# A change to a kernel

A Trainium2 kernel in raw Bass. Each change is traced through the code before it is run; then its result is given, and at the end why.

## The inputs

From the reference program:

~~~python
kernel_name = 'mk_flamingo_gated_d1_seqx_r4_794a13'
~~~

The reference program's inputs, by name, type and shape:

~~~text
x: float32 [2, 1024, 256]
ctx_768: float32 [2, 77, 192]
mask_BxS2_bk0: bool [2, 77]
g_xattn: float32 [1]
g_ffn: float32 [1]
L0_xattn_W_q: float32 [256, 512]
L0_xattn_W_k: float32 [192, 512]
L0_xattn_W_v: float32 [192, 512]
L0_xattn_W_o: float32 [512, 256]
L0_xattn_b_o: float32 [256]
L0_ffn_fast_b: float32 [16, 16]
L0_ffn_w_fc: float32 [1024, 256]
L0_ffn_w_proj: float32 [256, 1024]
L0_ffn_u: float32 [1024, 16]
L0_ffn_v: float32 [16, 256]
L0_ffn_gate: float32 []
~~~

## The kernel

This version passes the check below. Parts that the changes do not touch are left out, as marked.

~~~python
from contextlib import ExitStack
import concourse.bass as bass
from concourse import mybir
ALU = mybir.AluOpType
ACT = mybir.ActivationFunctionType
AX = mybir.AxisListType
F32 = mybir.dt.float32
F32R = mybir.dt.float32r
BF16 = mybir.dt.bfloat16
U8 = mybir.dt.uint8
P = 128
LN_EPS = 1e-5
SCALE_FLOOR = 1e-5
MASKED = -3.38e38
def block_kernel(nc, x, context, mask, g_xattn, g_ffn, w_q, w_k, w_v, w_o, b_o, fast_b, w_fc, w_proj,
                 u, v, gate, out):
    B, SEQ, D = x.shape
    J, C = context.shape[1:]
    INNER = w_q.shape[1]
    DH = 64
    HEADS = INNER // DH
    HID = w_fc.shape[0]
    RANK = u.shape[1]
    TT = 4
    TOK = TT * P
    NS = B * SEQ // TOK
    SPB = SEQ // TOK
    GROUPS = 4
    GP = P // GROUPS
    KD = D // P
    KI = INNER // P
    KH = HID // P
    HJ = HEADS * J
    HALF = HJ // 2
    BJ = B * J
    KC = (HJ + P - 1) // P
    CH = C // 2
    LASTROWS = HJ - (KC - 1) * P
    ATTN_SCALE = DH ** -0.5
    RING = 4
    ctx = ExitStack()
    with ctx:
        def sb(name, shape, dt=F32):
            return ctx.enter_context(nc.sbuf_tensor(name, shape, dt))
        def sem(name):
            return ctx.enter_context(nc.semaphore(name))
        with ExitStack() as passing:
            def early(name, shape, dt=F32):
                return passing.enter_context(nc.sbuf_tensor(name, shape, dt))
            wq_sb = early("wq_sb", [P, KD, INNER])
            wk_sb = early("wk_sb", [CH, 2, INNER])
            wv_sb = early("wv_sb", [CH, 2, INNER])
            wo_sb = early("wo_sb", [P, KI, D])
            wqT = early("wqT", [P, KI, D])
            kT = early("kT", [P, HEADS, BJ])
            vT = early("vT", [P, B, KI, 2 * P])
        pT_hi = sb("pT_hi", [P, KC, TOK], F32R)
        pT_lo = sb("pT_lo", [P, KC, TOK], F32R)
# ... lines 59 to 77 left out
        bo_row = sb("bo_row", [P, D])
        u_sb = sb("u_sb", [P, KH, RANK])
        v_sb = sb("v_sb", [RANK, D])
        fb_sb = sb("fb_sb", [RANK, RANK])
        gates = sb("gates", [P, 3])
        mask_row = sb("mask_row", [1, B, J], U8)
        ident = sb("ident", [P, P])
        ident_bf = sb("ident_bf", [P, P], BF16)
        ones = sb("ones", [P, P])
        ones_bf = sb("ones_bf", [P, P], BF16)
# ... lines 88 to 98 left out
        inv_scale1 = sb("inv_scale1", [P, KH])
        select = sb("select", [RANK, GROUPS, GP])
        fbT = sb("fbT", [RANK, P])
        bvT = sb("bvT", [P, KD, P], F32R)
        uT = sb("uT", [P, KH, P], F32R)
# ... lines 104 to 124 left out
        ps_s = ctx.enter_context(nc.psum_tensor("ps_s", [P, 2, 512], F32))
        ps_t = ctx.enter_context(nc.psum_tensor("ps_t", [P, 2, 512], F32))
        ps_h = ctx.enter_context(nc.psum_tensor("ps_h", [P, 2, 512], F32))
        ps_o = ctx.enter_context(nc.psum_tensor("ps_o", [P, 2, 512], F32))
        banks = [ps_s[:, 0], ps_s[:, 1], ps_t[:, 0], ps_t[:, 1], ps_h[:, 0], ps_h[:, 1], ps_o[:, 0], ps_o[:, 1]]
        x_in = [sem(f"x_in{s}") for s in range(NS)]
        ctx_in, wq_in, wk_in, wv_in, wo_in, bo_in, mask_in = map(
            sem, ("ctx_in", "wq_in", "wk_in", "wv_in", "wo_in", "bo_in", "mask_in"))
        wfc_in, wproj_in, lowrank_in, gates_in, out_stored = map(
            sem, ("wfc_in", "wproj_in", "lowrank_in", "gates_in", "out_stored"))
        ident_ready, pads_ready, consts_ready, ident_bf_ready, tanh_ready, mask_ready = map(
            sem, ("ident_ready", "pads_ready", "consts_ready", "ident_bf_ready", "tanh_ready", "mask_ready"))
        ctxT_filled, ctxT_ready, wqT_filled, wqT_ready = map(sem, ("ctxT_filled", "ctxT_ready", "wqT_filled", "wqT_ready"))
        k_filled, k_ready, v_filled, v_ready = map(sem, ("k_filled", "k_ready", "v_filled", "v_ready"))
        a_filled, a_hi_done, a_lo_done, vo_filled, vo_hi_done, vo_lo_done = map(
            sem, ("a_filled", "a_hi_done", "a_lo_done", "vo_filled", "vo_hi_done", "vo_lo_done"))
        scale1_done, abs2_done, scale2_done, below1_done, below2_done, above2_done, tern1_done, tern2_ready, tern2_half_ready, diag2_ready = map(
            sem, ("scale1_done", "abs2_done", "scale2_done", "below1_done", "below2_done", "above2_done", "tern1_done", "tern2_ready", "tern2_half_ready",
                  "diag2_ready"))
        u_ready, uT_filled, uT_hi_done, uT_ready, select_ready, bank0_filled, fbT_ready = map(
            sem, ("u_ready", "uT_filled", "uT_hi_done", "uT_ready", "select_ready", "bank0_filled", "fbT_ready"))
        bvT_filled, bvT_hi_done, bvT_ready, w1T_filled, w1T_ready, w2T_filled, w2T_ready = map(
            sem, ("bvT_filled", "bvT_hi_done", "bvT_ready", "w1T_filled", "w1T_ready", "w2T_filled", "w2T_ready"))
# ... lines 148 to 163 left out
        PER_S = KC + 2 * KD
        assert KC == TT + 1
        def probs_fill(i, c):
            return KD + PER_S * i + c
        def ln1_fill(i, k):
            return KD + PER_S * i + KC + k
        def ln2_fill(i, k, last):
            return KD + PER_S * i + KC + k + (0 if last else KD)
        def probs_views(c, to):
            if c < TT:
                return ps_t[:, c % 2].rearrange("p (k n) -> p k n", k=KC - 1), to[:, 0:KC - 1, P * c:P * c + P]
            return ps_t[0:LASTROWS, c % 2], to[0:LASTROWS, c]
        LN2_PARTS = (slice(0, TT - 1), slice(TT - 1, TT))
        A_BANKS = (7, 0, 1, 4, 5, 6, 7, 0)
        VO_BANKS = (2, 3, 4, 5, 4)
        SCORES0 = (ps_s, ps_o, ps_s, ps_o)
        POOL_SQUARES = (0, 1, 2, 4, 5, 6, 7)
        ACT_SQUARES = (3,)
        def squares_before(f, m):
            return len(POOL_SQUARES) * f + POOL_SQUARES.index(m)
        def batch(i):
            return i // SPB
        ATTN_OUT = (ps_s[:, 0], ps_s[:, 1], ps_o[:, 1], ps_s[:, 0])
        FFN_OUT = (ps_o[:, 0], ps_s[:, 1], ps_o[:, 0], ps_o[:, 1])
        FIRST_OUT = (ps_o[:, 0], ps_o[:, 1], ps_o[:, 0], ps_o[:, 1])
        LAST_Z = ps_s[:, 0]
        LAST_H = (ps_h[:, 0], ps_h[:, 1], ps_s[:, 1], ps_s[:, 0], ps_t[:, 0], ps_t[:, 1], ps_h[:, 0], ps_h[:, 1])
        LAST_DVE_RELUS = (1, 4)
        def wait_last_relu(engine, m):
            if m in LAST_DVE_RELUS:
                engine.wait_ge(dve_relu_done, LAST_DVE_RELUS.index(m) + 1)
            else:
                before = sum(n < m for n in LAST_DVE_RELUS)
                engine.wait_ge(relu_done, KH * (NS - 1) + m - before + 1)
        LAST_Y = (ps_o[:, 0], ps_o[:, 1], ps_s[:, 1], ps_s[:, 0])
        block = ctx.enter_context(nc.Block())
        @block.sync
        def _(sp):
            sp.dma_start(ctx_sb[0:J], context.rearrange("b j c -> j b c")).then_inc(ctx_in, 16)
            sp.dma_start(wk_sb[:], w_k.rearrange("(k p) n -> p k n", p=CH)).then_inc(wk_in, 16)
            sp.dma_start(wq_sb[:], w_q.rearrange("(k p) n -> p k n", p=P)).then_inc(wq_in, 16)
            sp.dma_start(x_sb[:, 0].rearrange("p t d -> p (t d)"), x_dram[0]).then_inc(x_in[0], 16)
            sp.dma_start(wv_sb[:], w_v.rearrange("(k p) n -> p k n", p=CH)).then_inc(wv_in, 16)
            sp.dma_start(mask_row[:], mask.rearrange("(a b) j -> a b j", a=1)).then_inc(mask_in, 16)
            sp.dma_start(wfc_sb[:], w_fc.rearrange("(p t) d -> p t d", t=KH)).then_inc(wfc_in, 16)
            for n, g in enumerate((g_xattn, g_ffn, gate)):
                sp.dma_start(gates[:, n:n + 1],
                             g.rearrange("(a b) -> a b", a=1).to_broadcast([P, 1])).then_inc(gates_in, 16)
            sp.wait_ge(pads_ready, 1)
            sp.dma_start(bo_row[0:1, :], b_o.rearrange("(a d) -> a d", a=1)).then_inc(bo_in, 16)
# ... lines 214 to 218 left out
            for s in range(1, NS):
                sp.dma_start(x_sb[:, s].rearrange("p t d -> p (t d)"), x_dram[s]).then_inc(x_in[s], 16)
            with sp.Fori(0, NS - 1) as s:
                sp.wait_ge(y_added, TT * s + TT)
# ... lines 223 to 228 left out
        def _(pool):
            pool.memset(ident[:], 0.0).then_inc(consts_ready, 1)
            pool.wait_ge(consts_ready, 1)
            pool.affine_select(out=ident[:], in_=ident[:], compare_op=ALU.not_equal, fill=1.0, base=0,
                               pattern=[[-1, P]], channel_multiplier=1).then_inc(ident_ready, 1)
            pool.memset(bo_row[:], 0.0).then_inc(pads_ready, 1)
# ... lines 235 to 244 left out
            def rstd1_step(i):
                pool.wait_ge(ln1_var, i + 1)
                pool.tensor_tensor(rstd1[:], var1[:], minus_half[:], ALU.pow).then_inc(ln1_rstd, 1)
            def rstd2_step(i, part):
                pool.wait_ge(ln2_var, 2 * i + part + 1)
                tiles = LN2_PARTS[part]
                pool.tensor_tensor(rstd2[:, tiles], var2[:, tiles], minus_half[:, tiles], ALU.pow).then_inc(ln2_rstd, 1)
            def normalise(i, t):
                pool.wait_ge(inv_done, TT * i + t + 1)
                p3 = probs[:, t].rearrange("p (h j) -> p h j", h=HEADS)
                pool.tensor_tensor(p3, p3, inv_sum[:, t].unsqueeze(2).to_broadcast([P, HEADS, J]),
                                   ALU.mult).then_inc(p_ready, 1)
            def square_step(f, m, head=False):
                pool.wait_ge(relu_done, KH * f + m + 1)
                if not (head and m < RING):
                    pool.wait_ge(r2_lo_done, KH * f + m - RING + 1)
                pool.tensor_tensor(square[:, m % RING], relu[:, m % RING], relu[:, m % RING],
                                   ALU.mult).then_inc(square_done, 1)
            def add_step(f, t):
                pool.wait_ge(y_scaled_done, TT * f + t + 1)
                pool.tensor_tensor(x_sb[:, f, t], y_scaled[:, t % 2], x_sb[:, f, t], ALU.add).then_inc(y_added, 1)
# ... lines 266 to 272 left out
            def below1_step(t):
                pool.wait_ge(scale1_done, 3)
                pool.tensor_scalar(below1[:, t], wfc_sb[:, t], scale1[:, t, 2:3], None, ALU.is_lt).then_inc(below1_done, 1)
            def below2_step(k):
                pool.wait_ge(scale2_done, 2)
                pool.tensor_scalar(below2[:, k], wproj_sb[:, k], scale2[:, k, 2:3], None, ALU.is_lt).then_inc(below2_done, 1)
            def above2_step(k):
                pool.tensor_scalar(above2[:], wproj_sb[:, k], scale2[:, k, 1:2], None, ALU.is_gt).then_inc(above2_done, 1)
            def ternary2_step(k):
                pool.wait_ge(below2_done, k + 1)
                pool.wait_ge(above2_done, k + 1)
                pool.tensor_tensor(tern2[:, k], above2[:], below2[:, k], ALU.subtract).then_inc(tern2_ready, 1)
# ... lines 285 to 298 left out
            def both(i, last=False, head=False):
# ... lines 300 to 308 left out
                square_step(f, 6)
                if not last:
                    rstd1_step(i + 1)
                square_step(f, 7)
# ... lines 313 to 327 left out
        def _(act):
            def split_hi(f, k, to):
                act.wait_ge(t_filled, f + 1)
                act.activation(to, k, ACT.Identity).then_inc(t_hi_done, 1)
            def split_ln(fill, to):
                for k in range(KD):
                    split_hi(fill(k), ps_t[:, (1 + k) % 2], to[:, k])
            def split_probs(i, c):
                split_hi(probs_fill(i, c), *probs_views(c, pT_hi))
            def exp_heads(t):
                act.wait_ge(max_done, t + 1)
                for h in range(HEADS):
                    half, g = divmod(h, HEADS // 2)
                    last = act.activation(probs[:, t, h * J:(h + 1) * J], SCORES0[t][:, half, g * J:(g + 1) * J], ACT.Exp,
                                          bias=neg_max[:, t, h:h + 1], accum_out=row_sum[:, t, h:h + 1])
                last.then_inc(exp_done, 1)
            def exp_step(i, t):
                act.wait_ge(shifted, TT * (i - 1) + t + 1)
                act.activation(probs[:, t], probs[:, t], ACT.Exp).then_inc(exp_done, 1)
            def relu_step(f, m, head=False):
                act.wait_ge(h_filled, KH * f + m + 1)
                if m - RING in POOL_SQUARES:
                    act.wait_ge(square_done, squares_before(f, m - RING) + 1)
                elif m < RING and m + RING in POOL_SQUARES and not head:
                    act.wait_ge(square_done, squares_before(f - 1, m + RING) + 1)
                act.activation(relu[:, m % RING], ps_h[:, m % 2], ACT.Relu, scale=scale1[:, m, 0:1]).then_inc(relu_done, 1)
            def normalise_xn(i):
                act.wait_ge(shift1_done, i)
                for t in range(TT):
                    last = act.activation(xn[:, t], x_sb[:, i, t], ACT.Identity, bias=shift1[:, t:t + 1],
                                          scale=rstd1[:, t:t + 1])
                last.then_inc(xn_ready, 1)
            def z_hi(f, to=ps_h[:, 1]):
                act.wait_ge(z_filled, f + 1)
                act.activation(z[:], to[:], ACT.Identity).then_inc(z_hi_done, 1)
            def square_full(f, m, head=False):
                act.wait_ge(relu_done, KH * f + m + 1)
                if not (head and m < RING):
                    act.wait_ge(r2_lo_done, KH * f + m - RING + 1)
                act.activation(square[:, m % RING], relu[:, m % RING], ACT.Square).then_inc(act_square_done, 1)
            def square_hi(f, m):
                act.wait_ge(relu_done, KH * f + m + 1)
                act.activation(r2_hi[:, m], relu[:, m % RING], ACT.Square).then_inc(r2_hi_done, 1)
# ... lines 371 to 376 left out
            def key_step(n):
                act.wait_ge(k_filled, n + 1)
                ps = banks[5 + n].rearrange("p (c n) -> p c n", c=2)[:, :, 0:BJ]
                to = kT[:, 4 * n:4 * n + 4].rearrange("p (c e) n -> p c e n", e=2)
                for e in range(2):
                    rows = slice(DH * e, DH * e + DH)
                    last = act.activation(to[rows, :, e], ps[rows], ACT.Identity, scale=ATTN_SCALE)
                last.then_inc(k_ready, 1)
# ... lines 385 to 389 left out
            key_step(1)
            for n in range(KD * KI):
                c, m = divmod(n, KD)
                act.wait_ge(a_filled, n + 1)
# ... lines 394 to 412 left out
            def vo_step(n):
                act.wait_ge(vo_filled, n + 1)
                act.activation(vo_hi[:, 2 * n:2 * n + 2], banks[VO_BANKS[n]].rearrange("p (k d) -> p k d", k=2),
                               ACT.Identity, scale=tanh_g[:, 0:1]).then_inc(vo_hi_done, 1)
# ... lines 417 to 424 left out
            act.wait_ge(bank0_filled, 1)
            act.activation(fbT[:], banks[0][0:RANK, 0:P], ACT.Identity).then_inc(fbT_ready, 1)
            vo_step(3)
            vo_step(4)
# ... lines 429 to 434 left out
            def w1_step(k):
                act.wait_ge(w1T_filled, k + 1)
                act.activation(w1T[:, k], ps_o[:, k].bitcast(BF16).rearrange("p (t n) -> p t n", t=KH),
                               ACT.Identity).then_inc(w1T_ready, 1)
            def uT_step(n):
                act.wait_ge(uT_filled, n + 1)
                act.activation(uT[:, 4 * n:4 * n + 4], banks[4 + n].rearrange("p (t n) -> p t n", t=4),
                               ACT.Identity).then_inc(uT_hi_done, 1)
# ... lines 443 to 451 left out
            def w2_step(n):
                act.wait_ge(w2T_filled, n + 1)
                act.activation(w2T[:, 4 * n:4 * n + 4], ps_o[:, n].bitcast(BF16).rearrange("p (t d) -> p t d", t=4),
                               ACT.Identity).then_inc(w2T_ready, 1)
            def both(i, last=False, head=False):
                f = i - 1
                if head:
                    split_ln(lambda k: ln2_fill(f, k, False), x2nT_hi)
                    exp_step(i, 0)
                    z_hi(f)
                else:
                    z_hi(f)
                    exp_step(i, 0)
# ... lines 465 to 491 left out
                square_hi(f, 7)
                if not last:
                    normalise_xn(i + 1)
                    split_ln(lambda k: ln1_fill(i, k), xnT_hi)
# ... lines 496 to 501 left out
            for m in range(KH):
                if m not in LAST_DVE_RELUS:
                    act.wait_ge(h_filled, KH * (NS - 1) + m + 1)
                    act.wait_ge(r2_lo_done, KH * (NS - 1) + m - RING + 1)
# ... lines 506 to 509 left out
        def _(dve):
            def settled():
                dve.wait_ge(ident_ready, 1)
            def ln1_stats_step(i, t):
                settled()
                dve.bn_stats(stats1[:, t], x_sb[:, i, t]).then_inc(ln1_stats, 1)
            def ln1_moments_step(i):
                dve.wait_ge(ln1_stats, TT * i + TT)
                settled()
                for t in range(TT):
                    last = dve.bn_aggr(moments1[:, t], stats1[:, t])
                last.then_inc(ln1_moments, 1)
                dve.wait_ge(ln1_moments, i + 1)
                dve.tensor_scalar(var1[:], moments1[:, :, 1], LN_EPS, None, ALU.add).then_inc(ln1_var, 1)
            def shift1_step(i):
                dve.wait_ge(ln1_rstd, i + 1)
                settled()
                dve.scalar_tensor_tensor(out=shift1[:], in0=moments1[:, :, 0], scalar=-1.0, in1=rstd1[:],
                                         op0=ALU.mult, op1=ALU.mult).then_inc(shift1_done, 1)
            def ln1_normalise():
                dve.wait_ge(ln1_rstd, 1)
                for t in range(TT):
                    last = dve.tensor_scalar(xn[:, t], x_sb[:, 0, t], moments1[:, t, 0:1], rstd1[:, t:t + 1],
                                             ALU.subtract, ALU.mult)
                last.then_inc(xn_ready, 1)
            def residual_add(i, t, at=ATTN_OUT):
                dve.wait_ge(o_filled, TT * i + t + 1)
                dve.tensor_tensor(x_sb[:, i, t], at[t][:, 0:D], x_sb[:, i, t], ALU.add).then_inc(x2_done, 1)
            def ln2_stats_step(i, t):
                dve.wait_ge(x2_done, TT * i + t + 1)
                settled()
                dve.bn_stats(stats2[:, t], x_sb[:, i, t]).then_inc(ln2_stats, 1)
            def ln2_moments_step(i, t):
                dve.wait_ge(ln2_stats, TT * i + t + 1)
                settled()
                dve.bn_aggr(moments2[:, t], stats2[:, t]).then_inc(ln2_moments, 1)
            def residual(i, t, at=ATTN_OUT):
                residual_add(i, t, at)
                ln2_stats_step(i, t)
                ln2_moments_step(i, t)
            def ln2_var_step(i, part):
                tiles = LN2_PARTS[part]
                dve.wait_ge(ln2_moments, TT * i + tiles.stop)
                dve.tensor_scalar(var2[:, tiles], moments2[:, tiles, 1], LN_EPS, None, ALU.add).then_inc(ln2_var, 1)
            def ln2_normalise(i, part):
                dve.wait_ge(ln2_rstd, 2 * i + part + 1)
                for t in range(LN2_PARTS[part].start, LN2_PARTS[part].stop):
                    last = dve.tensor_scalar(x2n[:, t], x_sb[:, i, t], moments2[:, t, 0:1], rstd2[:, t:t + 1],
                                             ALU.subtract, ALU.mult)
                last.then_inc(x2n_ready, 1)
            def split_lo(f, ps, hi, lo):
                dve.wait_ge(t_hi_done, f + 1)
                dve.tensor_tensor(lo, ps, hi.bitcast(F32), ALU.subtract).then_inc(t_lo_done, 1)
            def split_probs(i, c):
                ps, hi = probs_views(c, pT_hi)
                split_lo(probs_fill(i, c), ps, hi, probs_views(c, pT_lo)[1])
            def split_xn(i, k):
                split_lo(ln1_fill(i, k), ps_t[:, (1 + k) % 2], xnT_hi[:, k], xnT_lo[:, k])
            def split_x2n(i, k, last=False):
                split_lo(ln2_fill(i, k, last), ps_t[:, (1 + k) % 2], x2nT_hi[:, k], x2nT_lo[:, k])
            heads4 = ps_s[:, :, 0:HALF].rearrange("p b (h j) -> p b h j", h=HEADS // 2)
            def shift_step(i, t):
                dve.wait_ge(s_filled, TT * i + t + 1)
                dve.tensor_reduce(neg_max[:, t], heads4, AX.X, ALU.max, negate=True).then_inc(max_done, 1)
                dve.wait_ge(max_done, TT * i + t + 1)
                shift = neg_max[:, t].rearrange("p (b h) -> p b h", b=2).unsqueeze(3).to_broadcast([P, 2, HEADS // 2, J])
                dve.tensor_tensor(probs[:, t].rearrange("p (b h j) -> p b h j", b=2, h=HEADS // 2), heads4, shift,
                                  ALU.add).then_inc(shifted, 1)
            def sum_step(i, t):
                dve.wait_ge(exp_done, TT * i + t + 1)
                dve.tensor_reduce(row_sum[:, t], probs[:, t].rearrange("p (h j) -> p h j", h=HEADS), AX.X,
                                  ALU.add).then_inc(sum_done, 1)
                dve.wait_ge(sum_done, TT * (i - 1) + t + 1)
                dve.reciprocal(inv_sum[:, t], row_sum[:, t]).then_inc(inv_done, 1)
            def normalise_last(i):
                dve.wait_ge(inv_done, TT * i + TT)
                p3 = probs[:, TT - 1].rearrange("p (h j) -> p h j", h=HEADS)
                dve.tensor_tensor(p3, p3, inv_sum[:, TT - 1].unsqueeze(2).to_broadcast([P, HEADS, J]),
                                  ALU.mult).then_inc(p_last_ready, 1)
            def z_lo(f, to=ps_h[:, 1]):
                dve.wait_ge(z_hi_done, f + 1)
                rows = slice(2 * GP, 3 * GP)
                dve.tensor_tensor(z[rows], to[rows], z[rows].bitcast(F32), ALU.subtract).then_inc(z_ready, 1)
            def split_square(f, m):
                if m in POOL_SQUARES:
                    dve.wait_ge(square_done, squares_before(f, m) + 1)
                else:
                    dve.wait_ge(act_square_done, len(ACT_SQUARES) * f + ACT_SQUARES.index(m) + 1)
                dve.wait_ge(r2_hi_done, KH * f + m + 1)
                dve.tensor_tensor(r2_lo[:, m], square[:, m % RING], r2_hi[:, m].bitcast(F32),
                                  ALU.subtract).then_inc(r2_lo_done, 1)
            def y_step(f, t, head=False):
                dve.wait_ge(y_filled, TT * f + t + 1)
                if not (head and t < 2):
                    dve.wait_ge(y_added, TT * f + t - 1)
                dve.tensor_tensor(y_scaled[:, t % 2], FFN_OUT[t][:, 0:D], col_scale[:],
                                  ALU.mult).then_inc(y_scaled_done, 1)
            dve.wait_ge(x_in[0], 16)
            for t in range(TT):
                ln1_stats_step(0, t)
            ln1_moments_step(0)
            ln1_normalise()
            dve.tensor_copy(ident_bf[:], ident[:]).then_inc(ident_bf_ready, 1)
            dve.tensor_copy(select[:], ident[0:RANK, 0:GP].unsqueeze(1).to_broadcast([RANK, GROUPS, GP])).then_inc(select_ready, 1)
            for n in range(KD * KI):
                c, m = divmod(n, KD)
                dve.wait_ge(a_hi_done, n + 1)
                view = [a[:, m, :, 2 * c * J:2 * (c + 1) * J].rearrange("p b (h j) -> p h b j", h=2) for a in (a_lo, a_hi)]
                dve.tensor_tensor(view[0], banks[A_BANKS[n]][:, 0:2 * BJ].rearrange("p (h b j) -> p h b j", h=2, b=B),
                                  view[1].bitcast(F32), ALU.subtract).then_inc(a_lo_done, 1)
            for k in range(KD):
                split_lo(k, ps_t[:, (1 + k) % 2], xnT_hi[:, k], xnT_lo[:, k])
            dve.wait_ge(wfc_in, 16)
            dve.tensor_reduce(scale1[:, :, 0], wfc_sb[:], AX.X, ALU.add, apply_absolute_value=True).then_inc(scale1_done, 1)
            dve.wait_ge(scale1_done, 1)
            dve.tensor_scalar(scale1[:, :, 0], scale1[:, :, 0], 1.0 / D, SCALE_FLOOR, ALU.mult, ALU.max).then_inc(scale1_done, 1)
            dve.wait_ge(scale1_done, 2)
            dve.tensor_scalar(scale1[:, :, 1], scale1[:, :, 0], 0.5, None, ALU.mult)
            dve.tensor_scalar(scale1[:, :, 2], scale1[:, :, 0], -0.5, None, ALU.mult).then_inc(scale1_done, 1)
            def ternary1(t):
                dve.wait_ge(below1_done, t + 1)
                dve.scalar_tensor_tensor(out=tern1[:, t], in0=wfc_sb[:, t], scalar=scale1[:, t, 1:2], in1=below1[:, t],
                                         op0=ALU.is_gt, op1=ALU.subtract).then_inc(tern1_done, 1)
            def max_step(t):
                dve.wait_ge(s_filled, t + 1)
                heads = SCORES0[t][:, :, 0:HALF].rearrange("p b (h j) -> p b h j", h=HEADS // 2)
                dve.tensor_reduce(neg_max[:, t], heads, AX.X, ALU.max, negate=True).then_inc(max_done, 1)
            def inv_step(t):
                dve.wait_ge(exp_done, t + 1)
                dve.reciprocal(inv_sum[:, t], row_sum[:, t]).then_inc(inv_done, 1)
            def vo_step(n):
                dve.wait_ge(vo_hi_done, n + 1)
                dve.scalar_tensor_tensor(out=vo_lo[:, 2 * n:2 * n + 2],
                                         in0=banks[VO_BANKS[n]].rearrange("p (k d) -> p k d", k=2),
                                         scalar=tanh_g[:, 0:1], in1=vo_hi[:, 2 * n:2 * n + 2].bitcast(F32),
                                         op0=ALU.mult, op1=ALU.subtract).then_inc(vo_lo_done, 1)
            max_step(0)
            dve.wait_ge(abs2_done, KD)
            dve.tensor_scalar(scale2[:, :, 0], scale2[:, :, 0], 1.0 / HID, SCALE_FLOOR, ALU.mult, ALU.max).then_inc(scale2_done, 1)
            dve.wait_ge(scale2_done, 1)
            dve.tensor_scalar(scale2[:, :, 1], scale2[:, :, 0], 0.5, None, ALU.mult)
            dve.tensor_scalar(scale2[:, :, 2], scale2[:, :, 0], -0.5, None, ALU.mult).then_inc(scale2_done, 1)
            dve.reciprocal(inv_scale1[:], scale1[:, :, 0]).then_inc(scale1_done, 1)
            dve.wait_ge(scale1_done, 4)
            dve.wait_ge(lowrank_in, 48)
            dve.wait_ge(gates_in, 48)
            dve.wait_ge(consts_ready, 10)
            for g in range(GROUPS):
                last = dve.scalar_tensor_tensor(out=u_groups[:, :, GP * g:GP * g + RANK], in0=u_sb[:], scalar=gates[:, 2:3],
                                                in1=inv_scale1[:].unsqueeze(2).to_broadcast([P, KH, RANK]),
                                                op0=ALU.mult, op1=ALU.mult)
            last.then_inc(u_ready, 1)
            for k in range(KD):
                last = dve.tensor_scalar(diag2[:, k], ident[:], scale2[:, k, 0:1], tanh_g[:, 1:2], ALU.mult, ALU.mult)
            last.then_inc(diag2_ready, 1)
            max_step(1)
            inv_step(0)
            dve.wait_ge(tanh_ready, 1)
            vo_step(0)
            for t in range(4):
                ternary1(t)
            max_step(2)
            inv_step(1)
            vo_step(1)
            for t in range(4, KH):
                ternary1(t)
            max_step(3)
            inv_step(2)
            vo_step(2)
            for s in range(1, NS):
                dve.wait_ge(x_in[s], 16)
            for t in range(TT):
                ln1_stats_step(1, t)
            ln1_moments_step(1)
            inv_step(3)
            normalise_last(0)
            vo_step(3)
            vo_step(4)
            split_probs(0, 0)
            split_probs(0, 1)
            dve.wait_ge(bvT_hi_done, 1)
            cols = slice(3 * GP, 4 * GP)
            dve.tensor_tensor(bvT[:, :, cols], banks[1][:, 0:KD * P].rearrange("p (k n) -> p k n", k=KD)[:, :, cols],
                              bvT[:, :, cols].bitcast(F32), ALU.subtract).then_inc(bvT_ready, 1)
            split_probs(0, 2)
            split_probs(0, 3)
            shift1_step(1)
            split_probs(0, 4)
            dve.wait_ge(below2_done, KD)
            dve.scalar_tensor_tensor(out=tern2[:, 1], in0=wproj_sb[:, 1], scalar=scale2[:, 1, 1:2], in1=below2[:, 1],
                                     op0=ALU.is_gt, op1=ALU.subtract).then_inc(tern2_half_ready, 1)
            def uT_split(n):
                dve.wait_ge(uT_hi_done, n + 1)
                rows = slice(GP, 2 * GP)
                dve.tensor_tensor(uT[rows, 4 * n:4 * n + 4], banks[4 + n][rows].rearrange("p (t n) -> p t n", t=4),
                                  uT[rows, 4 * n:4 * n + 4].bitcast(F32), ALU.subtract).then_inc(uT_ready, 1)
            residual(0, 0, FIRST_OUT)
            uT_split(0)
            residual(0, 1, FIRST_OUT)
            uT_split(1)
            residual(0, 2, FIRST_OUT)
            ln2_var_step(0, 0)
            split_xn(0, 0)
            split_xn(0, 1)
            residual(0, 3, FIRST_OUT)
            ln2_var_step(0, 1)
            ln2_normalise(0, 0)
            ln2_normalise(0, 1)
            def both(i, last=False, head=False):
                f = i - 1
                if head:
                    shift_step(i, 0)
                    split_x2n(f, 0)
                    split_x2n(f, 1)
                else:
                    shift_step(i, 0)
                    z_lo(f)
                if not last:
                    ln1_stats_step(i + 1, 0)
                sum_step(i, 0)
                shift_step(i, 1)
                if head:
                    z_lo(f)
                if not last:
                    ln1_stats_step(i + 1, 1)
                    ln1_stats_step(i + 1, 2)
                split_square(f, 0)
                sum_step(i, 1)
                shift_step(i, 2)
                split_probs(i, 0)
                split_square(f, 1)
                sum_step(i, 2)
                if not last:
                    ln1_stats_step(i + 1, 3)
                shift_step(i, 3)
                split_probs(i, 1)
                split_square(f, 2)
                sum_step(i, 3)
                normalise_last(i)
                split_probs(i, 2)
                if not last:
                    ln1_moments_step(i + 1)
                split_square(f, 3)
                split_probs(i, 3)
                split_probs(i, 4)
                split_square(f, 4)
                split_square(f, 5)
                residual_add(i, 0)
                split_square(f, 6)
                ln2_stats_step(i, 0)
                if not last:
                    shift1_step(i + 1)
                ln2_moments_step(i, 0)
                residual_add(i, 1)
                split_square(f, 7)
                ln2_stats_step(i, 1)
                ln2_moments_step(i, 1)
                residual_add(i, 2)
                y_step(f, 0, head=head)
                ln2_stats_step(i, 2)
                ln2_moments_step(i, 2)
                ln2_var_step(i, 0)
                if not last:
                    split_xn(i, 0)
                    split_xn(i, 1)
                residual(i, 3)
                ln2_var_step(i, 1)
                ln2_normalise(i, 0)
                ln2_normalise(i, 1)
                y_step(f, 1, head=head)
                y_step(f, 2)
                split_x2n(i, 0, last)
                split_x2n(i, 1, last)
                y_step(f, 3)
            both(1, head=True)
            with dve.Fori(2, NS - 1) as i:
                both(i)
            both(NS - 1, last=True)
            f = NS - 1
            z_lo(f, LAST_Z)
            def last_relu(m):
                dve.wait_ge(h_filled, KH * f + m + 1)
                dve.tensor_scalar(relu[:, m % RING], LAST_H[m], scale1[:, m, 0:1], 0.0, ALU.mult,
                                  ALU.max).then_inc(dve_relu_done, 1)
            def last_square(m):
                wait_last_relu(dve, m)
                dve.tensor_tensor(square[:, m % RING], relu[:, m % RING], relu[:, m % RING],
                                  ALU.mult).then_inc(square_odd_done, 1)
            def last_split(m):
                dve.wait_ge(square_odd_done if m % 2 else square_even_done, m // 2 + 1)
                dve.wait_ge(r2_hi_done, KH * f + m + 1)
                dve.tensor_tensor(r2_lo[:, m], square[:, m % RING], r2_hi[:, m].bitcast(F32),
                                  ALU.subtract).then_inc(r2_lo_done, 1)
# ... lines 803 to 824 left out
        def _(pe):
            pe.wait_ge(ident_ready, 1)
            for n in range(6):
                pe.transpose(banks[7][:, 0:P], ident[:], ident[:])
            pe.wait_ge(ctx_in, 16)
            for k in range(2):
                for b in range(B):
                    at = P * (B * k + b)
                    last = pe.transpose(banks[0][0:CH, at:at + J], ctx_sb[0:J, b, CH * k:CH * k + CH], ident[0:J, 0:J])
            last.then_inc(ctxT_filled, 1)
            def project_context(bank, w, c):
                for k in range(2):
                    last = pe.matmul(bank[:, 0:BJ], w[:, k, P * c:P * c + P], ctxT[:, k],
                                     start=(k == 0), stop=(k == 1))
                return last
            def transpose_ln(src, fill):
                for k in range(KD):
                    if fill(k) is not None:
                        pe.wait_ge(t_lo_done, fill(k) - 1)
                    for t in range(TT):
                        last = pe.transpose(ps_t[:, (1 + k) % 2, P * t:P * t + P], src[:, t, P * k:P * k + P], ident[:])
                    last.then_inc(t_filled, 1)
            def transpose_probs(i, c):
                if c < TT - 1:
                    pe.wait_ge(p_ready, (TT - 1) * i + c + 1)
                elif c == TT - 1:
                    pe.wait_ge(p_last_ready, i + 1)
                pe.wait_ge(t_lo_done, probs_fill(i, c) - {0: 0, 1: 2}.get(c, 1))
                for n in range(TT):
                    t, chunk = (c, n) if c < TT else (n, KC - 1)
                    rows = P if c < TT else LASTROWS
                    last = pe.transpose(ps_t[0:rows, c % 2, P * n:P * n + P], probs[:, t, P * chunk:P * chunk + rows],
                                        ident[:])
                last.then_inc(t_filled, 1)
            def scores(i, t, first=False, to=ps_s):
                if t == 0 and not first:
                    pe.wait_ge(x2_done, TT * i)
                    pe.wait_ge(y_scaled_done, TT * (i - 2) + 2)
                elif not first:
                    pe.wait_ge(shifted, TT * (i - 1) + t)
                for half in range(2):
                    cols = slice(HALF * half, HALF * half + HALF)
                    ps = to[:, half, 0:HALF]
                    pe.matmul(ps, ones_bf[:], mask_bias[:, batch(i), cols], start=True, stop=False)
                    for k in range(KD):
                        hi, lo = xnT_hi[:, k, P * t:P * t + P], xnT_lo[:, k, P * t:P * t + P]
                        pe.matmul(ps, hi, a_hi[:, k, batch(i), cols], start=False, stop=False)
                        pe.matmul(ps, hi, a_lo[:, k, batch(i), cols], start=False, stop=False)
                        last = pe.matmul(ps, lo, a_hi[:, k, batch(i), cols], start=False, stop=(k == KD - 1))
                last.then_inc(s_filled, 1)
            def attend(i, t, head=False, first=False):
                if first:
                    if t >= 2:
                        pe.wait_ge(x2_done, t - 1)
                elif t == 0:
                    pe.wait_ge(shifted, TT * i)
                elif t == 2 and head:
                    pe.wait_ge(w2T_ready, 2)
                elif t == 2:
                    pe.wait_ge(y_scaled_done, TT * (i - 1))
                elif t == 3:
                    pe.wait_ge(x2_done, TT * i + 1)
                ps = (FIRST_OUT if first else ATTN_OUT)[t][:, 0:D]
                pe.wait_ge(t_lo_done, probs_fill(i, t) + 1)
                for c in range(KC):
                    if t == 0 and c == KC - 1:
                        pe.wait_ge(t_lo_done, probs_fill(i, c) + 1)
                    rows = P if c < KC - 1 else LASTROWS
                    hi, lo = pT_hi[0:rows, c, P * t:P * t + P], pT_lo[0:rows, c, P * t:P * t + P]
                    at = batch(i) * KC + c
                    pe.matmul(ps, hi, vo_hi[0:rows, at], start=(c == 0), stop=False)
                    pe.matmul(ps, hi, vo_lo[0:rows, at], start=False, stop=False)
                    last = pe.matmul(ps, lo, vo_hi[0:rows, at], start=False, stop=(c == KC - 1))
                last.then_inc(o_filled, 1)
            def low_rank(f, to=ps_h[:, 1]):
                for k, hi in ((0, True), (0, False), (1, False), (1, True)):
                    if hi:
                        last = pe.matmul(to, bvT[:, k], x2nT_hi[:, k], start=(k == 0), stop=(k == 1))
                    else:
                        pe.matmul(to[0:3 * GP], bvT[:, k, 0:3 * GP], x2nT_lo[:, k], start=False, stop=False)
                last.then_inc(z_filled, 1)
            def hidden_main(f, m, to=None):
                ps = ps_h[:, m % 2] if to is None else to
                for k in range(KD):
                    pe.matmul(ps, w1T[:, k, m], x2nT_hi[:, k], start=(k == 0), stop=False)
                    pe.matmul(ps, w1T[:, k, m], x2nT_lo[:, k], start=False, stop=False)
            def hidden_low(m, to=None):
                pe.matmul(ps_h[:, m % 2] if to is None else to, uT[:, m], z[:], start=False, stop=True).then_inc(h_filled, 1)
            def hidden(f, m):
                if m == 1:
                    pe.wait_ge(z_ready, f + 1)
                else:
                    pe.wait_ge(relu_done, KH * f + m - 1)
                hidden_main(f, m)
                hidden_low(m)
            def project_out(f, t, head=False, tiles=range(KH)):
                if tiles[0] == 0:
# ... lines 922 to 925 left out
                    elif t == 2:
                        pe.wait_ge(y_scaled_done, TT * f + 1)
                    else:
                        pe.wait_ge(x2_done, TT * (f + 1) + {1: 2, 3: 3}[t])
                ps = FFN_OUT[t][:, 0:D]
# ... lines 931 to 938 left out
            def key_chunks(n):
                for c in range(2):
                    last = project_context(banks[5 + n][:, 256 * c:256 * c + 256], wk_sb, 2 * n + c)
                last.then_inc(k_filled, 1)
            for n in range(4):
                pe.transpose(banks[7][:, 0:P], ident[:], ident[:])
            pe.wait_ge(ctxT_ready, 1)
            pe.wait_ge(wk_in, 16)
            key_chunks(0)
            pe.wait_ge(wq_in, 16)
            for n in range(2):
                for c in range(2):
                    for k in range(KD):
                        cc = 2 * n + c
                        last = pe.transpose(banks[(1, 4)[n]][:, 256 * c + P * k:256 * c + P * k + P],
                                            wq_sb[:, k, P * cc:P * cc + P], ident[:])
                last.then_inc(wqT_filled, 1)
            key_chunks(1)
            pe.wait_ge(wqT_ready, 2)
            for n in range(KD * KI):
                c, m = divmod(n, KD)
                pe.wait_ge(k_ready, c // 2 + 1)
# ... lines 961 to 966 left out
            pe.wait_ge(xn_ready, 1)
            transpose_ln(xn, lambda k: None if k < 2 else k)
            pe.wait_ge(wv_in, 16)
            for n in range(2):
# ... lines 971 to 973 left out
                last.then_inc(v_filled, 1)
            pe.wait_ge(a_lo_done, KD * KI)
            pe.wait_ge(t_lo_done, KD)
            pe.wait_ge(mask_ready, 1)
            scores(0, 0, first=True)
            def value_out(n):
                if n == 4:
                    pe.wait_ge(vo_lo_done, 3)
                for q in range(2):
                    b, tile = divmod(2 * n + q, KC)
                    ps = banks[VO_BANKS[n]][:, D * q:D * q + D]
                    terms = [(vT[:, b, c, P * (tile - c):P * (tile - c) + P], wo_sb[:, c]) for c in (tile - 1, tile)
                             if 0 <= c < KI]
                    if tile == 0:
                        terms.append((head0_rows[:], bo_row[:]))
# ... lines 989 to 991 left out
            def scores0(t):
                if t >= 2:
                    pe.wait_ge(exp_done, t - 1)
                scores(0, t, first=True, to=SCORES0[t])
            pe.wait_ge(v_ready, 2)
            pe.wait_ge(wo_in, 16)
            pe.wait_ge(bo_in, 16)
            value_out(0)
            scores0(1)
            value_out(1)
            scores0(2)
            value_out(2)
            scores0(3)
            value_out(3)
            pe.wait_ge(select_ready, 1)
            pe.wait_ge(lowrank_in, 48)
            pe.wait_ge(diag2_ready, 1)
            pe.wait_ge(consts_ready, 9)
            pe.wait_ge(exp_done, 3)
            pe.matmul(banks[0][0:RANK, 0:P], fb_sb[:], select[:].rearrange("r g n -> r (g n)"), start=True, stop=True)
            for k in range(KD):
                last = pe.matmul(banks[0][:, P + P * k:P + P * k + P], ones[:], diag2[:, k], start=True, stop=True)
            last.then_inc(bank0_filled, 1)
            pe.wait_ge(vo_lo_done, 2)
            transpose_probs(0, 0)
            value_out(4)
            transpose_probs(0, 1)
            pe.wait_ge(fbT_ready, 1)
            for k in range(KD):
                last = pe.matmul(banks[1][:, P * k:P * k + P], v_sb[:, P * k:P * k + P], fbT[:], start=True, stop=True)
            last.then_inc(bvT_filled, 1)
            pe.wait_ge(ident_bf_ready, 1)
            pe.wait_ge(tern1_done, KH)
            pe.wait_ge(exp_done, 4)
            for k in range(KD):
                ps = ps_o[:, k].bitcast(BF16)
                for m in range(KH):
                    last = pe.transpose(ps[:, P * m:P * m + P], tern1[:, m, P * k:P * k + P], ident_bf[:])
                last.then_inc(w1T_filled, 1)
            def transpose_u(n):
                for q in range(4):
                    last = pe.transpose(banks[4 + n][:, P * q:P * q + P], u_groups[:, 4 * n + q], ident[:])
                last.then_inc(uT_filled, 1)
            pe.wait_ge(u_ready, 1)
            pe.wait_ge(vo_lo_done, 5)
            transpose_u(0)
            transpose_probs(0, 2)
            transpose_probs(0, 3)
            transpose_u(1)
            transpose_probs(0, 4)
            pe.wait_ge(w1T_ready, 1)
            attend(0, 0, first=True)
            pe.wait_ge(w1T_ready, 2)
            attend(0, 1, first=True)
            attend(0, 2, first=True)
            pe.wait_ge(xn_ready, 2)
            transpose_ln(xn, lambda k: ln1_fill(0, k))
            attend(0, 3, first=True)
            pe.wait_ge(col_ready, 1)
            pe.wait_ge(bvT_ready, 1)
            pe.wait_ge(uT_ready, 2)
            def transpose_w2():
                pe.wait_ge(tern2_ready, 1)
                pe.wait_ge(tern2_half_ready, 1)
                pe.wait_ge(x2_done, TT)
                t2 = tern2[:].rearrange("p k (q t) -> p k t q", t=KH)
                for n in range(2):
                    ps = ps_o[:, n].bitcast(BF16).rearrange("p (t d) -> p t d", t=4)
                    for q in range(4):
                        for k in range(KD):
                            last = pe.transpose(ps[:, q, P * k:P * k + P], t2[:, k, 4 * n + q], ident_bf[:])
                    last.then_inc(w2T_filled, 1)
            def both(i, last=False, head=False):
                f = i - 1
                pe.wait_ge(t_lo_done, ln1_fill(f, KD - 1) + 1)
                scores(i, 0, first=head)
                if head:
                    transpose_w2()
                    pe.wait_ge(x2n_ready, 2)
                    transpose_ln(x2n, lambda k: ln2_fill(0, k, False))
                    scores(i, 1)
                pe.wait_ge(t_lo_done, ln2_fill(f, KD - 1, False) + 1)
                if not head:
                    pe.wait_ge(relu_done, KH * f)
                low_rank(f)
                hidden_main(f, 0)
                if not head:
                    scores(i, 1)
                pe.wait_ge(z_ready, f + 1)
                hidden_low(0)
                hidden(f, 1)
                transpose_probs(i, 0)
                scores(i, 2)
                hidden(f, 2)
                hidden(f, 3)
                scores(i, 3)
                transpose_probs(i, 1)
                hidden(f, 4)
                hidden(f, 5)
                hidden(f, 6)
                transpose_probs(i, 2)
                hidden(f, 7)
                transpose_probs(i, 3)
                transpose_probs(i, 4)
                project_out(f, 0, head, tiles=range(0, 4))
                attend(i, 0, head)
                attend(i, 1)
                attend(i, 2)
                project_out(f, 0, tiles=range(4, KH))
                if not last:
                    pe.wait_ge(xn_ready, i + 2)
                    transpose_ln(xn, lambda k: ln1_fill(i, k))
                attend(i, 3)
                project_out(f, 1)
                project_out(f, 2)
                pe.wait_ge(x2n_ready, 2 * i + 2)
                transpose_ln(x2n, lambda k: ln2_fill(i, k, last))
                project_out(f, 3)
            both(1, head=True)
            with pe.Fori(2, NS - 1) as i:
                both(i)
            both(NS - 1, last=True)
            pe.wait_ge(t_lo_done, ln2_fill(NS - 1, KD - 1, True) + 1)
            f = NS - 1
            pe.wait_ge(y_scaled_done, TT * f - 2)
            low_rank(f, LAST_Z)
            pe.wait_ge(relu_done, KH * f)
            hidden_main(f, 0, LAST_H[0])
            hidden_main(f, 1, LAST_H[1])
            pe.wait_ge(z_ready, NS)
            hidden_low(0, LAST_H[0])
            hidden_low(1, LAST_H[1])
            for m in range(2, KH):
                if m >= 6:
                    wait_last_relu(pe, m - 6)
                hidden_main(f, m, LAST_H[m])
                hidden_low(m, LAST_H[m])
            def last_out(t, tiles):
                for m in tiles:
                    pe.wait_ge(r2_lo_done, KH * f + m + 1)
                    pe.matmul(LAST_Y[t][:, 0:D], r2_hi[:, m, P * t:P * t + P], w2T[:, m], start=(m == 0), stop=False)
                    last = pe.matmul(LAST_Y[t][:, 0:D], r2_lo[:, m, P * t:P * t + P], w2T[:, m],
                                     start=False, stop=(m == KH - 1))
                if tiles[-1] == KH - 1:
                    last.then_inc(y_filled, 1)
# ... lines 1137 to 1146 left out
_INS = ['x', 'ctx_768', 'mask_BxS2_bk0', 'g_xattn', 'g_ffn', 'L0_xattn_W_q', 'L0_xattn_W_k', 'L0_xattn_W_v',
        'L0_xattn_W_o', 'L0_xattn_b_o', 'L0_ffn_fast_b', 'L0_ffn_w_fc', 'L0_ffn_w_proj', 'L0_ffn_u', 'L0_ffn_v',
        'L0_ffn_gate']
def kernel(**inputs):
# ... lines 1151 to 1156 left out
    for name in _INS:
# ... lines 1158 to 1161 left out
        args.append(nc.dram_tensor(f"in_{name}_dram", a.shape, _mybir.dt.from_np(a.dtype), kind="ExternalInput").ap())
    shape = inputs['x'].shape
    args.append(nc.dram_tensor("out_0_dram", shape, _mybir.dt.float32, kind="ExternalOutput").ap())
# ... lines 1165 to 1168 left out
~~~

## The check

Each version is built for the chip and then run in the instruction-level simulator with its race detector on. The run must end, and the outputs must be finite and agree with the reference within bounds. A version can fail by a data race, a semaphore race, a deadlock, NaN or inf, wrong values, a read of memory that it has not written, or a refusal by the build. The simulator fills memory that was never written with NaN and refuses most reads of bytes that still belong to an earlier tile.

## Change 1, to the kernel above

~~~diff
--- before.py
+++ after.py
@@ -604,19 +604,23 @@
                     dve.wait_ge(y_added, TT * f + t - 1)
                 dve.tensor_tensor(y_scaled[:, t % 2], FFN_OUT[t][:, 0:D], col_scale[:],
                                   ALU.mult).then_inc(y_scaled_done, 1)
-            dve.wait_ge(x_in[0], 16)
-            for t in range(TT):
-                ln1_stats_step(0, t)
-            ln1_moments_step(0)
-            ln1_normalise()
-            dve.tensor_copy(ident_bf[:], ident[:]).then_inc(ident_bf_ready, 1)
-            dve.tensor_copy(select[:], ident[0:RANK, 0:GP].unsqueeze(1).to_broadcast([RANK, GROUPS, GP])).then_inc(select_ready, 1)
-            for n in range(KD * KI):
+            def a_split(n):
                 c, m = divmod(n, KD)
                 dve.wait_ge(a_hi_done, n + 1)
                 view = [a[:, m, :, 2 * c * J:2 * (c + 1) * J].rearrange("p b (h j) -> p h b j", h=2) for a in (a_lo, a_hi)]
                 dve.tensor_tensor(view[0], banks[A_BANKS[n]][:, 0:2 * BJ].rearrange("p (h b j) -> p h b j", h=2, b=B),
                                   view[1].bitcast(F32), ALU.subtract).then_inc(a_lo_done, 1)
+            dve.wait_ge(x_in[0], 16)
+            for t in range(TT):
+                ln1_stats_step(0, t)
+            ln1_moments_step(0)
+            for n in range(3):
+                a_split(n)
+            ln1_normalise()
+            for n in range(3, KD * KI):
+                a_split(n)
+            dve.tensor_copy(ident_bf[:], ident[:]).then_inc(ident_bf_ready, 1)
+            dve.tensor_copy(select[:], ident[0:RANK, 0:GP].unsqueeze(1).to_broadcast([RANK, GROUPS, GP])).then_inc(select_ready, 1)
             for k in range(KD):
                 split_lo(k, ps_t[:, (1 + k) % 2], xnT_hi[:, k], xnT_lo[:, k])
             dve.wait_ge(wfc_in, 16)
@@ -703,14 +707,19 @@
                 rows = slice(GP, 2 * GP)
                 dve.tensor_tensor(uT[rows, 4 * n:4 * n + 4], banks[4 + n][rows].rearrange("p (t n) -> p t n", t=4),
                                   uT[rows, 4 * n:4 * n + 4].bitcast(F32), ALU.subtract).then_inc(uT_ready, 1)
-            residual(0, 0, FIRST_OUT)
+            residual_add(0, 0, FIRST_OUT)
             uT_split(0)
-            residual(0, 1, FIRST_OUT)
-            uT_split(1)
-            residual(0, 2, FIRST_OUT)
+            ln2_stats_step(0, 0)
+            residual_add(0, 1, FIRST_OUT)
+            ln2_moments_step(0, 0)
+            ln2_stats_step(0, 1)
+            residual_add(0, 2, FIRST_OUT)
+            ln2_moments_step(0, 1)
+            ln2_stats_step(0, 2)
+            split_xn(0, 0)
+            ln2_moments_step(0, 2)
+            split_xn(0, 1)
             ln2_var_step(0, 0)
-            split_xn(0, 0)
-            split_xn(0, 1)
             residual(0, 3, FIRST_OUT)
             ln2_var_step(0, 1)
             ln2_normalise(0, 0)
@@ -719,6 +728,7 @@
                 f = i - 1
                 if head:
                     shift_step(i, 0)
+                    uT_split(1)
                     split_x2n(f, 0)
                     split_x2n(f, 1)
                 else:
@@ -727,9 +737,9 @@
                 if not last:
                     ln1_stats_step(i + 1, 0)
                 sum_step(i, 0)
-                shift_step(i, 1)
                 if head:
                     z_lo(f)
+                shift_step(i, 1)
                 if not last:
                     ln1_stats_step(i + 1, 1)
                     ln1_stats_step(i + 1, 2)
@@ -1049,7 +1059,6 @@
             attend(0, 3, first=True)
             pe.wait_ge(col_ready, 1)
             pe.wait_ge(bvT_ready, 1)
-            pe.wait_ge(uT_ready, 2)
             def transpose_w2():
                 pe.wait_ge(tern2_ready, 1)
                 pe.wait_ge(tern2_half_ready, 1)
@@ -1071,7 +1080,9 @@
                     transpose_ln(x2n, lambda k: ln2_fill(0, k, False))
                     scores(i, 1)
                 pe.wait_ge(t_lo_done, ln2_fill(f, KD - 1, False) + 1)
-                if not head:
+                if head:
+                    pe.wait_ge(uT_ready, 2)
+                else:
                     pe.wait_ge(relu_done, KH * f)
                 low_rank(f)
                 hidden_main(f, 0)
~~~

### Trace

1. The diff, in order.
 - Hunk 1: the A split becomes `a_split(n)`. Trips 0 to 2 move ahead of `ln1_normalise()`, trips 3 to 7 stay after it, and the `ident_bf` and `select` copies move after all of them. Touches `a_lo`, `A_BANKS`, `xn`, `a_lo_done`, `xn_ready`, `ident_bf_ready`, `select_ready`.
 - Hunk 2: the first block's residuals are opened up. `split_xn(0, 0)` and `split_xn(0, 1)` move ahead of `ln2_var_step(0, 0)`, and `uT_split(1)` leaves. Touches `x_sb`, `stats2`, `moments2`, `ps_t`, bank 4.
 - Hunk 3: `uT_split(1)` lands in the head, after `shift_step(1, 0)`. Touches bank 5 (`ps_h[:, 1]`), `uT`, `uT_ready`.
 - Hunk 4: `z_lo(f)` moves ahead of `shift_step(i, 1)`, in the head only.
 - Hunks 5 and 6: PE's `wait_ge(uT_ready, 2)` moves from before `transpose_w2` and `scores(1, 0)` to just before `low_rank(0)`.

2. Can `a_split(0)` to `a_split(2)` wait on something that needs `xn`? They wait for `a_hi_done` 1, 2, 3, which ACT raises after `a_filled` 1 to 3. PE fills A behind `wqT_ready` 2 and `k_ready` 1. Its `pe.wait_ge(xn_ready, 1)` stands after the loop. The printed ACT work before the loop is `key_step`, fed by `k_filled`. Parts of both loop bodies are left out; no printed line there needs `xn`. Banks 7 and 0 are reused at n = 6 and 7, whose earlier readers are splits 0 and 1, and those now run sooner. No cycle in the printed lines.

3. Is `ln1_normalise` still fed correctly? `ln1_moments_step(0)` raised `ln1_moments` to 1 and DVE waited for it before `var1`. The rstd comes from Pool, which needs only `ln1_var` 1. `wait_ge(ln1_rstd, 1)` is kept inside. The A splits write only `a_lo`. A later writer of `rstd1` is Pool after `ln1_var` 2, raised further down the DVE stream. Closed.

4. Do readers of `ident_bf` and `select` rely on their place? PE waits `select_ready` 1 before the `fb_sb` matmul and `ident_bf_ready` 1 before the w1 transposes. `transpose_w2` comes after those on PE. Both copies still precede the first `split_lo`, so PE's path to those waits, which goes through `t_lo_done` 2, does not need them in reverse. Counts: `a_lo_done` still reaches 8, in the same n order, and `xn_ready` gets one increment. Closed.

5. Hunk 2, RAW chains on DVE. The Trainium skill warns that the DRAIN does not make a same-engine read-after-write safe, so each chain needs a wait. `ln2_stats_step(0, 0)` waits `x2_done` 1; `ln2_moments_step(0, 0)` waits `ln2_stats` 1. For t = 1 and t = 2 the waits are 2 and 3. `ln2_var_step(0, 0)` waits `ln2_moments` 0 + 3 = 3, and all three moments precede it. `residual(0, 3)` supplies the fourth, and part 1 waits for 4. All chains carry a semaphore.

6. Does `split_xn` ahead of `ln2_var_step(0, 0)` make a circle? With KD = 2 and KC = 5, `ln1_fill(0, 0)` = 7 and `ln1_fill(0, 1)` = 8. The splits wait `t_hi_done` 8 and 9. ACT needs `t_filled` 8 and 9. PE reaches those transposes after `attend(0, 2)`, which waits `x2_done` 1, and after `xn_ready` 2. ACT gives `xn_ready` 2 after `shift1_done` 1, and `shift1_step(1)` is earlier on DVE. PE's own waits are `t_lo_done` 6 and 7; the five probs splits already make it 7. None of these printed links needs `ln2_var` 1. Part of ACT and Pool is left out. `attend(0, 3)` follows on PE with `x2_done` 2, and `residual_add(0, 1)` is issued before the splits. Closed.

7. Is bank 4 or 5 overwritten before its split? Bank 4 is read by `uT_split(0)`, still near the front. Bank 5 holds `transpose_u(1)` until `uT_split(1)`. PE's writes in between: `transpose_probs(0, 4)` to `ps_t`, `attend` to `ps_o`, `transpose_ln` to `ps_t`, `scores(1, 0)` and `scores(1, 1)` to `ps_s`, `transpose_w2` to `ps_o`. The first write to `ps_h` is `low_rank(0)` into `ps_h[:, 1]`, then `hidden_main(0, 0)` into `ps_h[:, 0]`. The relocated `pe.wait_ge(uT_ready, 2)` stands before both. It also precedes `hidden_low(0)`, the first reader of `uT`. ACT's read of bank 5 finishes before `uT_hi_done` 2, which `uT_split(1)` awaits. Its operands both start at partition 32, one in PSUM and one in SBUF, as in split 0. Closed.

8. Did PE's old wait order something else by transit? It implied DVE through `residual(0, 1)`. The next PE wait, `t_lo_done` 9 at the head of `both(1)`, implies DVE through `split_xn(0, 1)`, which now follows `residual_add(0, 2)` and `uT_split(0)`. No PE instruction lies between the old wait and that one. `scores(1, 0)` writes banks 0 and 1: `bvT_ready` 1 and `col_ready` 1 are kept. `transpose_w2` writes banks 6 and 7 behind `x2_done` 4. Nothing printed is lost.

9. Deadlock around `uT_split(1)`. DVE first runs `shift_step(1, 0)`, which waits `s_filled` 5. PE issues `scores(1, 0)` without `uT_ready` 2 now; had the old wait stayed, this would be a circle, but hunk 5 removed it. DVE then does `uT_split(1)` on `uT_hi_done` 2; PE issued `transpose_u(1)` long before. The place of ACT's `uT_step(1)` call is left out, though the earlier version needed it before residual 2 and so ahead of the head work. `scores(1, 1)` waits `shifted` 1, done. PE reaches the `uT_ready` 2 wait after `t_lo_done` for the x2n splits, and DVE issues `uT_split(1)` before those splits. Closed.

10. `z_lo(0)` ahead of `shift_step(1, 1)`. It waits `z_hi_done` 1; ACT's head order is x2n splits, `exp_step(1, 0)`, `z_hi(0)`. The exp needs `shifted` 1, and `z_hi` needs `z_filled` 1 from `low_rank(0)`, issued after `scores(1, 1)`, which needs only `shifted` 1. `sum_step(1, 0)` needs `exp_done` 5 from that exp. Nothing before `z_lo` needs `shifted` 2; PE first asks for it at `scores(1, 2)`, after `z_ready` 1. `neg_max` and `probs` of tile 1 are untouched by `z_lo`.

11. Middle trip, i = 2 in the Fori, and the last: with `head` False the DVE order is `sum_step`, `shift_step(i, 1)`, as before; PE takes `relu_done` KH * f as before. No step count changes, so loop thresholds hold.

12. Aliasing with the `passing` buffers: the moved operations read none of `wq_sb` to `vT`. `xn` is written later than before and its readers wait `xn_ready`. The layout is partly left out; nothing printed opens a fault.

13. Weighing: no fault found. The riskiest new access is the late `uT_split(1)` read of `ps_h[:, 1]` against `low_rank(0)`; the `if head: pe.wait_ge(uT_ready, 2)` line closes it, and its move avoids the circle with `shift_step(1, 0)`. The remaining risk lies in left-out ACT and Pool lines. The forecast is a pass.

Verdict before the run: it passes the check (chance of passing: 90 in 100).

### Result

The version passed the check.

## Why change 1 passed

A near version deadlocked:

~~~text
DeadlockException: Deadlock detected!
simulate(): machine quiescent with 35 timeline(s) still parked — deadlock:
  core 0 I-1708: parked on SemWait { wait: SyncWait { sync_type: semaphore, id: 149, ant_name: Some("uT_ready"), wait_mode: sem_ge_imm, wait_value: Some(2), wait_reg: None }, receive_overhead_ns: 12 }
  core 0 I-171: parked on SemWait { wait: SyncWait { sync_type: semaphore, id: 183, ant_name: Some("inv_done"), wait_mode: sem_ge_imm, wait_value: Some(5), wait_reg: None }, receive_overhead_ns: 35 }
[cut]
~~~

From that version to this one:

~~~diff
--- before.py
+++ after.py
@@ -1060,5 +1060,4 @@
             pe.wait_ge(col_ready, 1)
             pe.wait_ge(bvT_ready, 1)
-            pe.wait_ge(uT_ready, 2)
             def transpose_w2():
                 pe.wait_ge(tern2_ready, 1)
@@ -1082,5 +1081,7 @@
                     scores(i, 1)
                 pe.wait_ge(t_lo_done, ln2_fill(f, KD - 1, False) + 1)
-                if not head:
+                if head:
+                    pe.wait_ge(uT_ready, 2)
+                else:
                     pe.wait_ge(relu_done, KH * f)
                 low_rank(f)
~~~

The easiest place to break was the late `uT_split(1)`. DVE now issues it in the head of `both(1)`, after `shift_step(i, 0)`, and that step waits for `s_filled` 5, which only PE's `scores(1, 0)` raises. If PE waits for `uT_ready` 2 before those scores, PE waits for DVE and DVE waits for PE.

The near version kept `pe.wait_ge(uT_ready, 2)` ahead of `transpose_w2` and `both(1)`. Its message shows one instruction parked on `uT_ready` at 2 and another on `inv_done` at 5, which `sum_step(1, 0)` would raise. The message names no engines; by the code the first is PE and the second likely Pool's `normalise(1, 0)`. DVE's own park on `s_filled` is not in the printed part of the message, so it is inferred from the code.

In this version the wait stands under `if head:` just before `low_rank(f)`. PE has issued `scores(1, 0)` and `scores(1, 1)` by then, and DVE issues the split before the `split_x2n` calls that PE awaits one line earlier. The wait still precedes the first write to `ps_h[:, 1]`, which the split reads as bank 5, and the first read of `uT` in `hidden_low(0)`. The rule is from the code: a wait may not precede, on its engine, the work its increment depends on.

The trace in hindsight. The forecast was right. Step 9 decided it: it named the circle through `shift_step(1, 0)` and the moved wait; step 7 closed the bank 5 overwrite. Step 9's details hold too: PE issued `transpose_u(1)` long before, and `scores(1, 1)` waits for `shifted` 1 by `TT * 0 + 1`. Step 8 says "No PE instruction lies between the old wait and that one", which holds in the printed lines, since `transpose_w2` is only defined there. Steps 2, 6 and 9 rested partly on left-out ACT and Pool lines, among them the place of the `uT_step(1)` call; the pass settles those doubts for the simulator only. A chip run is not run.

To carry over. When a split or copy is moved later on one engine, past a wait that another engine's work must satisfy, check that the consumer's wait for it also moves past that work, yet stays before the first overwrite of the source bank and the first read of the result.
